# A change to a kernel

A Trainium2 kernel in Tile for eight cores. Each change is traced through the code before it is run; then its result is given, and at the end why.

## The inputs

From the reference program:

~~~python
kernel_name = 'mk_decoder_preln_d1_seqx_r4_a7534c'
~~~

The reference program's inputs, by name, type and shape, before any split over the cores:

~~~text
x: bfloat16 [16, 256, 512]
ctx_2048: bfloat16 [16, 256, 512]
mask_Bx1x2048_fk1: bfloat16 [16, 1, 512]
L0_attn_w_q: bfloat16 [512, 2048]
L0_attn_w_kv: bfloat16 [512, 1024]
L0_attn_w_dense: bfloat16 [2048, 512]
L0_xattn_Wq: bfloat16 [256, 256]
L0_xattn_bq: bfloat16 [256]
L0_xattn_Wk: bfloat16 [256, 256]
L0_xattn_bk: bfloat16 [256]
L0_xattn_Wv: bfloat16 [256, 256]
L0_xattn_bv: bfloat16 [256]
L0_ffn_Wg: bfloat16 [8, 512]
L0_ffn_W1: bfloat16 [8, 256, 512]
L0_ffn_W2: bfloat16 [8, 512, 256]
L0_ffn_W3: bfloat16 [8, 256, 512]
L0_ffn_bias: bfloat16 [8]
~~~

## The kernel

This version passes the check below.

~~~python
import concourse.bass as bass
import concourse.tile as tile
from concourse import mybir
BF = mybir.dt.bfloat16
HF = mybir.dt.float16
F32 = mybir.dt.float32
ALU = mybir.AluOpType
ACT = mybir.ActivationFunctionType
AX = mybir.AxisListType
CORES = ("core_a", "core_b", "hbm")
def input_shard_spec():
    return {
        "x": (CORES, None, None),
        "ctx_2048": (CORES, None, None),
        "mask_Bx1x2048_fk1": (CORES, None, None),
        "L0_ffn_W1": (CORES, None, None),
        "L0_ffn_W2": (CORES, None, None),
        "L0_ffn_W3": (CORES, None, None),
    }
def kernel(tc, ins, outs):
    nc = tc.nc
    out = outs[0]
    with (
        tc.sbuf_pool(name="const", bufs=1) as cp,
        tc.sbuf_pool(name="wts", bufs=1) as wtp,
        tc.sbuf_pool(name="heads", bufs=1) as hp,
        tc.sbuf_pool(name="work", bufs=2) as wp,
        tc.sbuf_pool(name="work1", bufs=1) as w1,
        tc.sbuf_pool(name="experts", bufs=1) as ep,
        tc.sbuf_pool(name="moe", bufs=3) as mp,
        tc.sbuf_pool(name="ptp", bufs=6) as ptp,
        tc.tile_pool(name="ps", bufs=3, space=bass.MemoryType.PSUM) as pp,
        tc.tile_pool(name="psx", bufs=1, space=bass.MemoryType.PSUM) as xp,
        tc.tile_pool(name="pss", bufs=1, space=bass.MemoryType.PSUM) as sp,
    ):
        with tc.block(schedule_with_timeline_sim=True):
            body(tc, nc, ins, out, cp, wtp, hp, wp, w1, ep, mp, ptp, pp, xp, sp)
def body(tc, nc, ins, out, cp, wtp, hp, wp, w1, ep, mp, ptp, pp, xp, sp):
    V, A, G, PE = nc.vector, nc.scalar, nc.gpsimd, nc.tensor
    def ps(shape, dt=F32, tag="a"):
        return (xp if tag == "x" else pp).tile(shape, dt, name="ps_" + tag, tag=tag)
    def xps(shape, dt=F32):
        return ps(shape, dt, tag="x")
    rot = [0, 0]
    def wide(shape, dt=F32):
        rot[0] += 1
        i = rot[0] % 6
        return ps(shape, dt) if i % 2 == 0 else sp.tile(shape, dt, name="sb", offset=i // 2 * 2048)
    def alt(shape, dt=F32):
        rot[1] += 1
        return xps(shape, dt) if rot[1] % 2 else sp.tile(shape, dt, name="sb", offset=6144)
    def tail(shape):
        rot[0] += 1
        i = rot[0] % 5
        return sp.tile(shape, F32, name="sb", offset=i * 2048) if i < 4 else ps(shape)
    def load(q, t, src, **kw):
        q.dma_start(out=t, in_=src, **kw)
    xs = [cp.tile([128, 512], BF, name=f"x_{i}") for i in range(4)]
    xr = ins["x"].rearrange("b (t p) h -> p (b t) h", p=128)
    wkv = wtp.tile([128, 4, 1024], BF, name="wkv", offset=16384)
    wkvr = ins["L0_attn_w_kv"].rearrange("(k p) e -> p k e", p=128)
    wq = wtp.tile([128, 4, 2048], BF, name="wq", offset=0)
    wqr = ins["L0_attn_w_q"].rearrange("(k p) e -> p k e", p=128)
    wd = cp.tile([128, 16, 512], BF, name="wd")
    wdr = ins["L0_attn_w_dense"].rearrange("(k p) e -> p k e", p=128)
    w13 = ep.tile([128, 4, 512], BF, name="w13", offset=0)
    w2n = ep.tile([128, 4, 256], BF, name="w2n", offset=4096)
    xw = cp.tile([128, 3, 2, 256], BF, name="xw")
    ctx = cp.tile([128, 4, 512], BF, name="ctx")
    bqk = cp.tile([128, 2, 2], BF, name="bqk")
    bv = cp.tile([128, 256], BF, name="bv")
    mk = cp.tile([128, 8], BF, name="mk")
    wg = cp.tile([8, 512], BF, name="wg")
    eb = cp.tile([128, 8], BF, name="eb")
    S, Q = nc.sync, nc.gpsimd
    warm = cp.tile([128, 512], BF, name="warm")
    V.memset(warm[:], 1.0)
    one = cp.tile([1, 1], F32, name="one")
    V.memset(one[:], 0.0)
    load(S, xs[0][:], xr[:, 0, :])
    load(nc.scalar, xs[1][:], xr[:, 1, :])
    A.activation(one[:], one[:], ACT.Exp)
    load(nc.scalar, bqk[:, 0, :], ins["L0_xattn_bq"].rearrange("(m p) -> p m", p=128), allow_slow_non_contiguous=True)
    load(nc.scalar, bqk[:, 1, :], ins["L0_xattn_bk"].rearrange("(m p) -> p m", p=128), allow_slow_non_contiguous=True)
    load(nc.scalar, bv[:], ins["L0_xattn_bv"][None, :].broadcast_to([128, 256]))
    load(nc.scalar, mk[:], ins["mask_Bx1x2048_fk1"].rearrange("b o (t p) -> p (b o t)", p=128), allow_slow_non_contiguous=True)
    load(nc.scalar, wg[:], ins["L0_ffn_Wg"][:, :])
    load(nc.scalar, eb[:], ins["L0_ffn_bias"][None, :].broadcast_to([128, 8]))
    load(S, wkv[:, :, 0:512], wkvr[:, :, 0:512])
    load(S, wkv[:, :, 512:1024], wkvr[:, :, 512:1024])
    for i in range(4):
        load(S, wq[:, :, i * 512:(i + 1) * 512], wqr[:, :, i * 512:(i + 1) * 512])
    for i in range(2):
        load(S, wd[:, i * 8:(i + 1) * 8, :], wdr[:, i * 8:(i + 1) * 8, :])
    load(S, ctx[:], ins["ctx_2048"].rearrange("b (t p) h -> p (b t) h", p=128))
    for i, n in enumerate(["L0_xattn_Wk", "L0_xattn_Wq", "L0_xattn_Wv"]):
        load(S, xw[:, (1, 0, 2)[i]], ins[n].rearrange("(t p) c -> p t c", p=128))
    for i in (2, 3):
        load(S, xs[i][:], xr[:, i, :])
    load(S, w13[:, 0:2, :], ins["L0_ffn_W1"].rearrange("e (t p) h -> p (e t) h", p=128))
    load(S, w13[:, 2:4, :], ins["L0_ffn_W3"].rearrange("e (t p) h -> p (e t) h", p=128))
    load(S, w2n[:], ins["L0_ffn_W2"].rearrange("e (t p) h -> p (e t) h", p=128))
    identb = cp.tile([128, 128], BF, name="identb")
    identh = cp.tile([128, 128], HF, name="identh")
    for t in (identb, identh):
        V.memset(t[:], 1.0)
        G.affine_select(out=t[:], in_=t[:], pattern=[[1, 128]], compare_op=ALU.is_equal, fill=0.0, base=0, channel_multiplier=-1)
    mhalf = cp.tile([128, 2], F32, name="mhalf")
    V.memset(mhalf[:], -0.5)
    p = xps([128, 512])
    for _ in range(9):
        PE.matmul(p[:], warm[:, 0:128], warm[:], start=True, stop=True)
    wed = nc.dram_tensor("wed", [8, 128, 3072], BF)
    def expert_prep():
        mine = ep.tile([128, 3, 1024], BF, name="mine", offset=6144)
        for j in range(2):
            for half in range(2):
                p = alt([128, 8, 128], BF)
                for i in range(4):
                    k, f = half * 2 + i // 2, i % 2
                    PE.transpose(p[:, i, :], w13[:, j * 2 + f, k * 128:(k + 1) * 128], identb[:])
                yield 0.3
                A.copy(mine[:, j, half * 512:(half + 1) * 512], p[:, 0:4, :].rearrange("p a b -> p (a b)"))
        p = alt([128, 8, 128], BF)
        for kf in range(2):
            for ht in range(4):
                PE.transpose(p[:, kf * 4 + ht, :], w2n[:, ht, kf * 128:(kf + 1) * 128], identb[:])
        A.copy(mine[:, 2, :], p[:].rearrange("p a b -> p (a b)"))
        with tc.collective(replica_groups=[list(range(8))], shared_outs=[wed[:]], sems=1) as cc:
            (recv,) = cc.sems
            n = cc.remote_dma_broadcast_einops(wed[:], mine[:].rearrange("p a f -> p (a f)"), remote_sem=recv, repeat="R p f -> S R p f")
            cc.wait_inc(recv, n, acquire=[wed[:]])
        yield 0.5
    def load_experts():
        we = []
        for e in range(8):
            if e < 4:
                t = ep.tile([128, 3, 1024], BF, name=f"we{e}", offset=e * 6144)
            else:
                t = wtp.tile([128, 3, 1024], BF, name=f"we{e}", offset=(e - 4) * 6144)
            nc.sync.dma_start(out=t[:].rearrange("p a f -> p (a f)"), in_=wed[e])
            we.append(t)
        return we
    xwT = cp.tile([128, 3, 2, 256], BF, name="xwT")
    wgT = cp.tile([128, 4, 8], HF, name="wgT")
    xk = cp.tile([128, 2, 2, 2, 512], HF, name="xk")
    xv = cp.tile([128, 2, 4, 16, 17], BF, name="xv")
    bqkf = cp.tile([128, 2, 2], F32, name="bqkf")
    mkf = cp.tile([128, 8], F32, name="mkf")
    ebf = cp.tile([128, 8], F32, name="ebf")
    eo = cp.tile([128, 2], F32, name="eo")
    kb = cp.tile([128, 2, 2], F32, name="kb")
    def cross_prep():
        with tc.issue_after(first[1].ins):
            consts()
        yield 0.1
        yield from cross_wts()
    first = []
    def consts():
        V.tensor_copy(bqkf[:], bqk[:])
        V.tensor_copy(mkf[:], mk[:])
        V.tensor_copy(ebf[:], eb[:])
        oddi = cp.tile([128, 2], mybir.dt.int32, name="oddi")
        G.iota(oddi[:], pattern=[[0, 2]], base=0, channel_multiplier=1)
        V.tensor_scalar(oddi[:], oddi[:], 16, None, op0=ALU.bitwise_and)
        V.tensor_scalar(eo[:, 1:2], oddi[:, 1:2], 1.0 / 16, None, op0=ALU.mult)
        V.tensor_scalar(eo[:, 0:1], oddi[:, 0:1], -1.0 / 16, 1.0, op0=ALU.mult, op1=ALU.add)
        for par in range(2):
            V.tensor_scalar(kb[:, :, par], bqkf[:, 1, :], eo[:, par:par + 1], None, op0=ALU.mult)
    def cross_wts():
        for i in range(3):
            p = alt([128, 8, 128], BF)
            for kc in range(2):
                for ot in range(2):
                    PE.transpose(p[:, kc * 2 + ot, :], xw[:, i, ot, kc * 128:(kc + 1) * 128], identb[:])
            yield 0.3
            A.copy(xwT[:, i].rearrange("p a b -> p (a b)"), p[:, 0:4, :].rearrange("p a b -> p (a b)"))
        p = alt([128, 8, 128], BF)
        for k in range(4):
            PE.transpose(p[:, k, 0:8], wg[:, k * 128:(k + 1) * 128], identb[0:8, 0:8])
        V.tensor_copy(wgT[:], p[:, 0:4, 0:8])
    def cross_kv(b, act=False):
        V.memset(xv[:, b, :, :, 16:17], 1.0)
        for m in range(2):
            p = alt([128, 512])
            for kc in range(2):
                PE.matmul(p[:], xwT[:, 1, kc, m * 128:(m + 1) * 128], ctx[:, b * 2 + kc, :], start=kc == 0, stop=kc == 1)
            yield 0.5
            for par in range(2):
                if act:
                    A.activation(xk[:, b, m, par, :], p[:], ACT.Identity, scale=eo[:, par:par + 1], bias=kb[:, m, par:par + 1])
                else:
                    V.tensor_scalar(xk[:, b, m, par, :], p[:], eo[:, par:par + 1], kb[:, m, par:par + 1], op0=ALU.mult, op1=ALU.add)
        for st in range(4):
            p = alt([128, 512])
            for kc in range(2):
                PE.matmul(p[:, 0:256], ctx[:, b * 2 + kc, st * 128:(st + 1) * 128], xwT[:, 2, kc, :], start=kc == 0, stop=kc == 1)
            yield 0.3
            V.tensor_tensor(xv[:, b, st, :, 0:16], p[:, 0:256].rearrange("p (h d) -> p h d", d=16), bv[:].rearrange("p (h d) -> p h d", d=16), op=ALU.add)
            G.tensor_scalar(xv[:, b, st], xv[:, b, st], mkf[:, b * 4 + st:b * 4 + st + 1], None, op0=ALU.mult)
    def layernorm(src, dst, tag):
        st6 = wp.tile([128, 6], F32, name=f"st6{tag}")
        mv = wp.tile([128, 2], F32, name=f"mv{tag}")
        ve = wp.tile([128, 1], F32, name=f"ve{tag}")
        rstd = wp.tile([128, 1], F32, name=f"rstd{tag}")
        V.bn_stats(st6[:], src)
        V.bn_aggr(mv[:], st6[:])
        V.tensor_scalar(ve[:], mv[:, 1:2], 1e-5, None, op0=ALU.add)
        G.tensor_tensor(rstd[:], ve[:], mhalf[:, 0:1], op=ALU.pow)
        return lambda: V.tensor_scalar(dst, src, mv[:, 0:1], rstd[:], op0=ALU.subtract, op1=ALU.mult)
    x1 = [[cp.tile([128, 512], F32, name=f"x1_{b}{t}") for t in range(2)] for b in range(2)]
    x2 = x1
    ob = xs
    sa_scale = 128.0 ** -0.5
    rall = cp.tile([128, 192], F32, name="rall")
    def safe_self_scores(g, qT, kT, P0, P1):
        for h in range(4):
            for t in range(2):
                p = ps([128, 256])
                PE.matmul(p[:], qT[:, h, t * 128:(t + 1) * 128], kT[:, g, :], start=True, stop=True)
                sc = wp.tile([128, 256], F32, name="sc_safe")
                V.tensor_scalar(sc[:], p[:], sa_scale, None, op0=ALU.mult)
                G.affine_select(out=sc[:], in_=sc[:], pattern=[[-1, 256]], compare_op=ALU.is_ge, fill=-1e30, base=t * 128, channel_multiplier=1)
                nm = wp.tile([128, 1], F32, name="nm_safe")
                V.reduce_max(nm[:], sc[:], axis=AX.X)
                V.tensor_scalar(nm[:], nm[:], -1.0, None, op0=ALU.mult)
                pr = wp.tile([128, 256], BF, name="pr_safe")
                A.activation(pr[:], sc[:], ACT.Exp, bias=nm[:])
                p = ps([128, 2, 128], BF)
                for s2 in range(t + 1):
                    PE.transpose(p[:, s2, :], pr[:, s2 * 128:(s2 + 1) * 128], identb[:])
                V.tensor_copy(P0[:, h, t * 128:(t + 1) * 128], p[:, 0, :])
                if t:
                    V.tensor_copy(P1[:, h, :], p[:, 1, :])
    sa = {}
    def self_kv(b, safe=False):
        pt = ps if safe else alt if b else wide
        xn = [wp.tile([128, 512], HF, name=f"xn{t}") for t in range(2)]
        scale = [layernorm(xs[b * 2 + t][:], xn[t][:], f"s{t}") for t in range(2)]
        xnT = wp.tile([128, 4, 256], HF, name="xnT")
        for t in range(2):
            scale[t]()
            p = pt([128, 4, 128], HF)
            for k in range(4):
                PE.transpose(p[:, k, :], xn[t][:, k * 128:(k + 1) * 128], identh[:])
            dst = xnT[:, :, t * 128:(t + 1) * 128]
            first.append(V.tensor_copy(dst, p[:]))
        yield 0.5
        kT = wp.tile([128, 4, 256], HF, name="kT")
        wk_, wv_ = wkv[:, :, 0:512], wkv[:, :, 512:1024]
        if safe:
            wk_, wv_ = ptp.tile([128, 4, 512], BF, name="PT")[:], ptp.tile([128, 4, 512], BF, name="PT")[:]
            load(S, wk_, wkvr[:, :, 0:512])
            load(S, wv_, wkvr[:, :, 512:1024])
        for g2 in range(2):
            p = pt([128, 2, 256])
            for g in range(2):
                e = (g2 * 2 + g) * 128
                for k in range(4):
                    PE.matmul(p[:, g, :], wk_[:, k, e:e + 128], xnT[:, k, :], start=k == 0, stop=k == 3)
            yield 1.0
            V.tensor_copy(kT[:, g2 * 2:g2 * 2 + 2, :], p[:])
        v = wp.tile([128, 2, 4, 129], BF, name="v")
        V.memset(v[:, :, :, 128:129], 1.0)
        for t in range(2):
            p = pt([128, 512])
            for k in range(4):
                PE.matmul(p[:], xnT[:, k, t * 128:(t + 1) * 128], wv_[:, k, :], start=k == 0, stop=k == 3)
            yield 1.0
            A.copy(v[:, t, :, 0:128], p[:].rearrange("p (g d) -> p g d", d=128))
        sa[b] = xnT, kT, v
    def self_attn(b, safe=False):
        pt = ps if b or safe else wide
        xnT, kT, v = sa[b]
        cT = []
        ctp = []
        def turn():
            g, cn = ctp.pop(0)
            p = pt([128, 2, 4, 128], HF)
            for t in range(2):
                for i in range(4):
                    PE.transpose(p[:, t, i, :], cn[:, t, i, :], identh[:])
            c = hp.tile([128, 2, 4, 128], HF, name=f"cT{g}", offset=8192 + g * 2048)
            V.tensor_copy(c[:], p[:])
            cT.append(c)
        def project(g):
            wq_ = wq[:, :, g * 512:(g + 1) * 512] if not safe else ptp.tile([128, 4, 512], BF, name="PT")[:]
            if safe:
                load(S, wq_, wqr[:, :, g * 512:(g + 1) * 512])
            qT = wp.tile([128, 4, 256], HF, name="qT")
            for h2 in range(2):
                p = pt([128, 2, 256])
                for h in range(2):
                    e = (h2 * 2 + h) * 128
                    for k in range(4):
                        PE.matmul(p[:, h, :], wq_[:, k, e:e + 128], xnT[:, k, :], start=k == 0, stop=k == 3)
                yield 1.0
                (A.copy if h2 else V.tensor_copy)(qT[:, h2 * 2:h2 * 2 + 2, :], p[:])
            return qT
        qT = yield from project(0)
        for g in range(4):
            cn = hp.tile([128, 2, 4, 128], HF, name=f"cn{g}", offset=g * 2048)
            P0 = wp.tile([128, 4, 256], BF, name="P0")
            P1 = wp.tile([128, 4, 128], BF, name="P1")
            if safe:
                safe_self_scores(g, qT, kT, P0, P1)
                if ctp:
                    turn()
            else:
                for h2 in range(2):
                    p = pt([128, 2, 256])
                    hs = slice(h2 * 2, h2 * 2 + 2)
                    PE.matmul(p[:], kT[:, g, 0:128], qT[:, hs, :], start=True, stop=True)
                    A.activation(P0[:, hs, :], p[:], ACT.Exp, scale=sa_scale)
                p = pt([128, 4, 128])
                PE.matmul(p[:], kT[:, g, 128:256], qT[:, :, 128:256], start=True, stop=True)
                yield 0.8
                A.activation(P1[:], p[:], ACT.Exp, scale=sa_scale)
                if ctp:
                    turn()
                    yield 0.6
                G.affine_select(out=P0[:, :, 0:128], in_=P0[:, :, 0:128], pattern=[[0, 4], [1, 128]], compare_op=ALU.is_ge, fill=0.0, base=0, channel_multiplier=-1)
                G.affine_select(out=P1[:], in_=P1[:], pattern=[[0, 4], [1, 128]], compare_op=ALU.is_ge, fill=0.0, base=0, channel_multiplier=-1)
            if g < 3:
                qT = yield from project(g + 1)
            for t in range(2):
                for h2 in range(2):
                    p = pt([128, 2, 129])
                    for h in range(2):
                        hh = h2 * 2 + h
                        PE.matmul(p[:, h, :], P0[:, hh, t * 128:(t + 1) * 128], v[:, 0, g, :], start=True, stop=t == 0)
                        if t == 1:
                            PE.matmul(p[:, h, :], P1[:, hh, :], v[:, 1, g, :], start=False, stop=True)
                    yield 0.25
                    c = b * 96 + g * 8 + t * 4 + h2 * 2
                    ri = rall[:, c:c + 2, None]
                    V.reciprocal(ri, p[:, :, 128:129])
                    V.tensor_tensor(cn[:, t, h2 * 2:h2 * 2 + 2, :], p[:, :, 0:128], ri.broadcast_to([128, 2, 128]), op=ALU.mult)
            ctp.append((g, cn))
        turn()
        yield 0.6
        for t in range(2):
            p = pt([128, 512])
            for k in range(16):
                PE.matmul(p[:], cT[k // 4][:, t, k % 4, :], wd[:, k, :], start=k == 0, stop=k == 15)
                if k % 4 == 3:
                    yield 1.0
            V.tensor_tensor(x1[b][t][:], p[:], xs[b * 2 + t][:], op=ALU.add)
    qs = {}
    def cross_q(b):
        xn = [wp.tile([128, 512], HF, name=f"xn{t}") for t in range(2)]
        scale = [layernorm(x1[b][t][:], xn[t][:], f"s{t}") for t in range(2)]
        q = qs[b] = wp.tile([128, 2, 512], HF, name="q")
        p = [ps([128, 512]) if b else sp.tile([128, 512], F32, name="sb", offset=m * 2048) for m in range(2)]
        for kc in range(2):
            scale[kc]()
            for m in range(2):
                PE.matmul(p[m][:], xwT[:, 0, kc, m * 128:(m + 1) * 128], xn[kc][:], start=kc == 0, stop=kc == 1)
        yield 1.0
        for m in range(2):
            V.tensor_scalar(q[:, m, :], p[m][:], bqkf[:, 0, m:m + 1], None, op0=ALU.add)
    def safe_cross_scores(b, m, par, q, negb, PT):
        for tt in range(4):
            s = sp.tile([128, 4, 512], F32, name="s", offset=0)
            for j in range(4):
                r = slice(j * 32, j * 32 + 32)
                PE.matmul(s[:, j, :], q[r, m, tt * 128:(tt + 1) * 128], xk[r, b, m, par, :], start=True, stop=True)
            pr = ptp.tile([128, 4, 512], BF, name="PT")
            for j2 in range(2):
                xs = ptp.tile([128, 2, 512], F32, name="PT")
                V.tensor_tensor(xs[:], s[:, j2 * 2:j2 * 2 + 2, :], negb[:, None, :].broadcast_to([128, 2, 512]), op=ALU.add)
                nm = wp.tile([128, 2], F32, name="nm_safe2")
                V.reduce_max(nm[:], xs[:], axis=AX.X)
                V.tensor_scalar(nm[:], nm[:], -0.25, None, op0=ALU.mult)
                for j in range(2):
                    A.activation(pr[:, j2 * 2 + j, :], xs[:, j, :], ACT.Exp, scale=0.25, bias=nm[:, j:j + 1])
            for st in range(4):
                p = ps([128, 4, 128], BF)
                for j in range(4):
                    PE.transpose(p[:, j, :], pr[:, j, st * 128:(st + 1) * 128], identb[:])
                V.tensor_copy(PT[st][:, :, tt * 128:(tt + 1) * 128], p[:])
    def cross_attn(b, safe=False):
        q = qs[b]
        if safe:
            negb = w1.tile([128, 512], BF, name="negb")
            load(S, negb[:], ins["mask_Bx1x2048_fk1"][b].broadcast_to([128, 512]))
            V.tensor_scalar(negb[:], negb[:], 1.0, 1e30, op0=ALU.subtract, op1=ALU.mult)
        on = [w1.tile([128, 4, 8, 16], HF, name=f"on{m}") for m in range(2)]
        def pv(m, par, PT):
            p = ps([128, 4, 4, 17], tag="x")
            for tt in range(4):
                for j in range(4):
                    for st in range(4):
                        PE.matmul(p[:, tt, j, :], PT[st][:, j, tt * 128:(tt + 1) * 128], xv[:, b, st, m * 8 + j * 2 + par, :], start=st == 0, stop=st == 3)
                yield 0.4
            ri = wp.tile([128, 4, 4, 1], F32, name="rix")
            c = b * 96 + 32 + m * 32 + par * 16
            rs = rall[:, c:c + 16].rearrange("p (a b) -> p a b", a=4)[:, :, :, None]
            if safe:
                V.tensor_scalar(rs, p[:, :, :, 16:17], 0.5, None, op0=ALU.max)
                V.reciprocal(rs, rs)
            else:
                V.reciprocal(rs, p[:, :, :, 16:17])
            V.tensor_tensor(ri[:], rs, mkf[:, b * 4:b * 4 + 4, None, None].broadcast_to([128, 4, 4, 1]), op=ALU.mult)
            for tt in range(4):
                ov = on[m][:, tt].rearrange("p (j r) d -> p j r d", j=4)[:, :, par, :]
                V.tensor_tensor(ov, p[:, tt, :, 0:16], ri[:, tt].broadcast_to([128, 4, 16]), op=ALU.mult)
        def finish(m):
            p = ps([128, 4, 128], HF, tag="x")
            for tt in range(4):
                PE.transpose(p[:, tt, :], on[m][:, tt].rearrange("p h d -> p (h d)"), identh[:])
            yield 0.3
            V.tensor_tensor(x2[b][m][:], p[:].rearrange("p a b -> p (a b)"), x1[b][m][:], op=ALU.add)
            if safe:
                yield from moe_prep(b, m)
            else:
                spawn(moe_prep(b, m))
                if b and m:
                    spawn(check_sums())
        prev = iter(())
        for m in range(2):
            for par in range(2):
                PT = []
                if safe:
                    PT = [ptp.tile([128, 4, 512], BF, name="PT") for st in range(4)]
                    safe_cross_scores(b, m, par, q, negb, PT)
                    yield from pv(m, par, PT)
                    if par:
                        yield from finish(m)
                    continue
                for st in range(4):
                    s = sp.tile([128, 4, 512], F32, name="s", offset=0)
                    for j in range(4):
                        r = slice(j * 32, j * 32 + 32)
                        PE.matmul(s[:, j, :], xk[r, b, m, par, st * 128:(st + 1) * 128], q[r, m, :], start=True, stop=True)
                    t = ptp.tile([128, 4, 512], BF, name="PT")
                    for h in ((slice(0, 2), slice(2, 4)) if b else (slice(0, 4),)):
                        A.activation(t[:, h, :], s[:, h, :], ACT.Exp, scale=0.25)
                    PT.append(t)
                    yield 1.2
                    for _ in range(2):
                        d = next(prev, None)
                        if d:
                            yield d
                yield from prev
                prev = chain(pv(m, par, PT), finish(m)) if par else pv(m, par, PT)
        done.add(f"w{b}")
        yield from prev
    routed = {}
    def moe_prep(b, t):
        xf = wp.tile([128, 512], F32, name="xf")
        layernorm(x2[b][t][:], xf[:], "m")()
        yield 1.5
        hi = wp.tile([128, 512], HF, name="hi")
        lo = wp.tile([128, 512], HF, name="lo")
        V.tensor_copy(hi[:], xf[:])
        V.tensor_tensor(lo[:], xf[:], hi[:], op=ALU.subtract)
        hl = mp.tile([128, 2, 4, 128], HF, name="hl")
        tag = "x" if t else "a"
        p = ps([128, 2, 4, 128], HF, tag)
        for i, src in enumerate((hi, lo)):
            for k in range(4):
                PE.transpose(p[:, i, k, :], src[:, k * 128:(k + 1) * 128], identh[:])
        yield 0.8
        V.tensor_copy(hl[:], p[:])
        p = ps([128, 8], tag=tag)
        for i in range(2):
            for k in range(4):
                PE.matmul(p[:], hl[:, i, k, :], wgT[:, k, :], start=i == 0 and k == 0, stop=i == 1 and k == 3)
        yield 0.3
        r = wp.tile([128, 8], F32, name="r")
        A.activation(r[:], p[:], ACT.Exp, scale=-1.0)
        V.tensor_scalar(r[:], r[:], 1.0, None, op0=ALU.add)
        V.reciprocal(r[:], r[:])
        sc = wp.tile([128, 8], F32, name="sc")
        V.tensor_tensor(sc[:], r[:], ebf[:], op=ALU.add)
        mx = wp.tile([128, 8], F32, name="mx")
        wsel = wp.tile([128, 8], F32, name="wsel")
        den = wp.tile([128, 1], F32, name="den")
        V.max(mx[:], sc[:])
        V.scalar_tensor_tensor(wsel[:], sc[:], mx[:, 1:2], r[:], op0=ALU.is_ge, op1=ALU.mult)
        V.reduce_sum(den[:], wsel[:], axis=AX.X)
        V.reciprocal(den[:], den[:])
        wh = wp.tile([128, 8], HF, name="wh")
        V.tensor_scalar(wh[:], wsel[:], den[:], 0.5, op0=ALU.mult, op1=ALU.mult)
        yield 1.8
        wbc = mp.tile([128, 8, 128], BF, name="wbc")
        for e4 in range(2):
            p = ps([128, 4, 128], tag=tag)
            for e in range(4):
                i = e4 * 4 + e
                PE.matmul(p[:, e, :], wh[:, i:i + 1].broadcast_to([128, 128]), identh[:], start=True, stop=True)
            yield 0.3
            (A.copy if b and t and e4 else V.tensor_copy)(wbc[:, e4 * 4:e4 * 4 + 4, :], p[:])
        routed[b, t] = hl, wbc
        done.add(f"p{b}{t}")
    def moe(b, t, safe=False):
        hl, wbc = routed[b, t]
        last = b == 1 and t == 1 and not safe
        acc = ps([128, 512])
        for e in range(8):
            p = tail([128, 2, 2, 128]) if "w1" in done and not safe else ps([128, 2, 2, 128])
            for j in range(2):
                for f in range(2):
                    for k in range(4):
                        c = k * 256 + f * 128
                        PE.matmul(p[:, j, f, :], we[e][:, j, c:c + 128], hl[:, 0, k, :], start=k == 0, stop=k == 3)
            yield 1.1
            th = wp.tile([128, 2, 128], F32, name="th")
            A.activation(th[:], p[:, 0], ACT.Tanh, scale=0.5)
            v = wp.tile([128, 2, 128], BF, name="vw")
            V.tensor_tensor(v[:], p[:, 1], wbc[:, e:e + 1, :].broadcast_to([128, 2, 128]), op=ALU.mult)
            u = wp.tile([128, 2, 128], BF, name="u")
            V.scalar_tensor_tensor(u[:], th[:], 1.0, p[:, 0], op0=ALU.add, op1=ALU.mult)
            gw = wp.tile([128, 2, 128], BF, name="gw", bufs=3)
            (G if "w1" in done and e % 2 == 0 and e < 6 and not safe else V).tensor_tensor(gw[:], u[:], v[:], op=ALU.mult)
            for f in range(2):
                PE.matmul(acc[:], gw[:, f, :], we[e][:, 2, f * 512:(f + 1) * 512], start=e == 0 and f == 0, stop=e == 7 and f == 1)
            yield 0.5
        if last:
            for i in range(2):
                hs = slice(i * 256, i * 256 + 256)
                V.tensor_tensor(ob[3][:, hs], acc[:, hs], x2[b][t][:, hs], op=ALU.add)
            send_last(ob[3][:])
        else:
            V.tensor_tensor(ob[b * 2 + t][:], acc[:], x2[b][t][:], op=ALU.add)
            send(b, t)
    flag = w1.tile([1, 1], mybir.dt.int32, name="flag")
    def check_sums():
        yield 10.0
        fine = w1.tile([128, 192], F32, name="fine")
        V.tensor_scalar(fine[:], rall[:], 1e-30, None, op0=ALU.is_ge)
        V.scalar_tensor_tensor(fine[:], rall[:], 1e15, fine[:], op0=ALU.is_le, op1=ALU.mult)
        cnt = w1.tile([128, 2], F32, name="cnt")
        V.memset(cnt[:, 1:2], 1.0)
        V.reduce_sum(cnt[:, 0:1], fine[:], axis=AX.X)
        p = ps([128, 1], tag="x")
        PE.matmul(p[0:1, :], cnt[:, 0:1], cnt[:, 1:2], start=True, stop=True)
        bad = w1.tile([1, 16], F32, name="bad")
        V.tensor_scalar(bad[:], p[0:1, 0:1].broadcast_to([1, 16]), 192.0 * 128 - 0.5, None, op0=ALU.is_lt)
        bads = w1.tile([1, 8, 16], F32, name="bads")
        with tc.collective(replica_groups=[list(range(8))], shared_outs=[bads[:]], sems=1) as cc:
            (recv,) = cc.sems
            n = cc.remote_dma_broadcast_einops(bads[:], bad[:], remote_sem=recv, repeat="R p f -> S p R f")
            cc.wait_inc(recv, n, acquire=[bads[:]])
        V.reduce_max(flag[:], bads[:].rearrange("p r f -> p (r f)"), axis=AX.X)
    outr = out.rearrange("(r b) (t p) h -> p r (b t) h", r=8, p=128)
    def send_last(ob, n=2):
        st = hp.tile([128, 4096], BF, name="stage", offset=8192)
        w = 512 // n
        parts = [st[:, i * 8 * w:(i + 1) * 8 * w] for i in range(n)]
        with tc.collective(replica_groups=[list(range(8))], shared_outs=[st[:]], sems=n) as cc:
            for i in range(n):
                m = cc.remote_dma_broadcast_einops(parts[i].rearrange("p (r f) -> p r f", r=8), ob[:, i * w:(i + 1) * w], remote_sem=cc.sems[i], repeat="R p f -> S p R f")
            for i in range(n):
                cc.wait_inc(cc.sems[i], m, acquire=[parts[i]])
                nc.sync.dma_start(out=outr[:, :, 3, i * w:(i + 1) * w], in_=parts[i].rearrange("p (r f) -> p r f", r=8))
    def send(b, t):
        st = hp.tile([128, 4096], BF, name="stage", offset=t * 8192)[:] if b else wd[:, t * 8:t * 8 + 8, :].rearrange("p a f -> p (a f)")
        with tc.collective(replica_groups=[list(range(8))], shared_outs=[st], sems=1) as cc:
            (recv,) = cc.sems
            n = cc.remote_dma_broadcast_einops(st.rearrange("p (r f) -> p r f", r=8), ob[b * 2 + t][:], remote_sem=recv, repeat="R p f -> S p R f")
            cc.wait_inc(recv, n, acquire=[st])
        nc.sync.dma_start(out=outr[:, :, b * 2 + t, :], in_=st.rearrange("p (r f) -> p r f", r=8))
    def drain(*gens, rate=(1.0, 1.0), start=(0.0, 0.0)):
        live = [[start[i], i, g] for i, g in enumerate(gens)]
        while live:
            cur = min(live)
            for g in spawned:
                live.append([cur[0], len(rate), g])
                rate = rate + (1.0,)
            spawned.clear()
            cur = min(live)
            try:
                d = next(cur[2])
                cur[0] = max([c[0] for c in live if c is not cur]) + 0.01 if d is None else cur[0] + d / rate[cur[1]]
            except StopIteration:
                live.remove(cur)
    done = set()
    spawned = []
    spawn = spawned.append
    def mark(name):
        done.add(name)
        yield 0.0
    def gate(name):
        while name not in done:
            yield None
    def chain(*gens):
        for g in gens:
            yield from g
    def later(*makers):
        for make in makers:
            yield from make()
    we = []
    def experts():
        we.extend(load_experts())
        yield 0.0
    drain(chain(self_kv(0), later(lambda: self_attn(0))), chain(cross_prep(), cross_kv(0, True), expert_prep(), self_kv(1), cross_kv(1, True)), start=(0.0, 8.0), rate=(1.0, 0.4))
    drain(
        chain(cross_q(0), later(lambda: cross_attn(0)), mark("x0"), experts(), gate("p00"), later(lambda: moe(0, 0)), gate("p01"), later(lambda: moe(0, 1)), gate("p10"), later(lambda: moe(1, 0))),
        chain(later(lambda: self_attn(1)), cross_q(1), gate("x0"), later(lambda: cross_attn(1))),
    )
    drain(moe(1, 1))
    rv = nc.values_load(flag[0:1, 0:1], min_val=0, max_val=1)
    with tc.If(rv > 0, preferred_fallthrough_block=False):
        for i in range(4):
            load(S, xs[i][:], xr[:, i, :])
        for b in range(2):
            load(S, wd[:], wdr)
            drain(self_kv(b, True))
            drain(self_attn(b, True))
            drain(cross_q(b))
            drain(cross_attn(b, True))
            for t in range(2):
                drain(moe(b, t, True))
~~~

## The check

Each version is built for the chip and then run in the instruction-level simulator with its race detector on. The run must end, and the outputs must be finite and agree with the reference within bounds. A version can fail by a data race, a semaphore race, a deadlock, NaN or inf, wrong values, a read of memory that it has not written, or a refusal by the build. The simulator fills memory that was never written with NaN and refuses most reads of bytes that still belong to an earlier tile. Tile gives a tile its slot at its first write; tiles of one tag take their slots in the order in which the code first writes them, while other ready work may be reordered; a deadlock over slots is found when the kernel is built.

## Change 1, to the kernel above

~~~diff
--- before.py
+++ after.py
@@ -41,7 +41,7 @@
         return (xp if tag == "x" else pp).tile(shape, dt, name="ps_" + tag, tag=tag)
     def xps(shape, dt=F32):
         return ps(shape, dt, tag="x")
-    rot = [0, 0]
+    rot = [0, 0, 0]
     def wide(shape, dt=F32):
         rot[0] += 1
         i = rot[0] % 6
@@ -49,6 +49,10 @@
     def alt(shape, dt=F32):
         rot[1] += 1
         return xps(shape, dt) if rot[1] % 2 else sp.tile(shape, dt, name="sb", offset=6144)
+    def probs():
+        rot[2] += 1
+        i = rot[2] % 10
+        return ptp.tile([128, 4, 512], BF, name="PT") if i < 6 else hp.tile([128, 4, 512], BF, name="PS", offset=(i - 6) * 4096)
     def tail(shape):
         rot[0] += 1
         i = rot[0] % 5
@@ -433,7 +437,7 @@
                     for j in range(4):
                         r = slice(j * 32, j * 32 + 32)
                         PE.matmul(s[:, j, :], xk[r, b, m, par, st * 128:(st + 1) * 128], q[r, m, :], start=True, stop=True)
-                    t = ptp.tile([128, 4, 512], BF, name="PT")
+                    t = probs()
                     for h in ((slice(0, 2), slice(2, 4)) if b else (slice(0, 4),)):
                         A.activation(t[:, h, :], s[:, h, :], ACT.Exp, scale=0.25)
                     PT.append(t)
~~~

### Trace

1. Hunks, in order.
 - `rot = [0, 0, 0]` adds a third counter.
 - `probs()` is new. Of every ten calls, six return a `ptp` tile named "PT", and four return an `hp` tile named "PS" at offset 0, 4096, 8192 or 12288, of 4·512·2 = 4096 bytes.
 - In the fast path of `cross_attn`, `t = probs()` replaces the "PT" tile. Shape and dtype are the same.

2. Counter. `rot[2]` becomes 1 before its first use, and `wide`, `alt` and `tail` still use indices 0 and 1 only. This cannot disturb their rotations.

3. Size and legality. The last PS tile ends at 12288 + 4096 = 16384. `cT3` already ends at 8192 + 3·2048 + 2048 = 16384, so `hp` does not grow. ScalarE writes bf16 in SBUF and PE reads it as the stationary operand in `pv`, as with PT. Both are legal.

4. Call numbers in `cross_attn(0)`.
 - m=0, par=0: calls 1–4, all PT.
 - m=0, par=1: call 5 is PT, call 6 PS@0, call 7 PS@4096, call 8 PS@8192.
 - m=1, par=0: call 9 is PS@12288, calls 10–12 PT.
 - m=1, par=1: calls 13–15 PT, call 16 PS@0.

 For b=1, calls 17–19 take 4096, 8192 and 12288. PT itself has six slots, and at most five of these tiles are open before call 10, so PT is not the tight place.

5. Who else holds those bytes? `cn{g}` sits at g·2048 and `cT{g}` at 8192 + g·2048, so PS@0 covers cn0 and cn1, and PS@8192 covers cT0 and cT1. The second `drain` runs `cross_attn(0)` beside `self_attn(1)`, which writes exactly these tiles. Question: can both finish?

6. Code order of `self_attn(1)`, from its yields (rate 1).
 - `project(0)` ends at 2.0; g=0 takes 0.8 + 2.0 + 4·0.25 and ends at 5.8.
 - g=1: 0.8, then `turn()` writes cT0 at 6.6; 0.6 and `project(2)` lead to 9.2; the first write of cn1 is at about 9.45; g=1 ends at 10.2.
 - g=2 ends at 14.6 (cT1 at 11.0), g=3 at 17.0, and the last `turn` yields until 17.6.
 - The dense loop has t=0 from 17.6 to 21.6 and opens t=1's `p = pt([128, 512])` at 21.6.

7. Code order of `cross_attn(0)`. `cross_q(0)` ends at 1.0. Calls 1–4 are at 1.0, 2.2, 3.4 and 4.6, call 5 at 5.8. With two 0.4 yields of `prev`, call 6 is at 7.8 and call 7 at 9.8; then call 8 is at 11.0 and call 9 at 12.2. `finish(0)` completes at 17.7 and spawns `moe_prep(0, 0)`, which starts no later than about 18.9. After its 1.5 yield it opens `p = ps([128, 2, 4, 128], HF, tag)` with tag "a" by about 20.4, before 21.6.

8. PS@8192 (call 8) follows cT0's write at 6.6. cT0 is read by `PE.matmul(p[:], cT[k // 4][:, t, k % 4, :], ...)` for t=0 and t=1, so its release needs the dense t=1 matmuls. The exp of call 8 must wait for them. That alone is only a stall; a cycle needs dense t=1 to wait on call 8.

9. It does. Dense t=1's `p` is tag "a" (`pt = ps` since b=1), and tag "a" tiles are first written in code order. The `moe_prep(0, 0)` tile of step 7 precedes it. That tile's transposes need hi/lo, hence `x2[0][0]`, hence `finish(0)`, hence `pv(0,1)`, which reads `PT[3]` = PS@8192. Cycle: PS@8192 → cT0 release → dense t=1 → `moe_prep` tile of "a" → `pv(0,1)` → PS@8192.

10. A second cycle, if overlapping offsets are taken in code order. PS@0 (7.8) precedes cn1's first write (9.45), so cn1 waits for `pv(0,1)`. That again waits on PS@8192 and cT0. The dense work comes after cn1's four "a" tiles, which with three slots cannot drain while cn1 is blocked. Could PS@8192 take its bytes ahead of cT0 and escape? cT0's chain is far earlier in code and does not depend on call 8, so this is not to be expected.

11. Races and stale data. Overlapping tiles are serialised by slot release, so the conflict shows as waiting rather than as an unordered access. For b=1, the `stage` tiles of `send(1, t)` come later and are not reached.

12. Weighing. The cycle through cT0 and tag "a" holds on the printed order of first writes and comes before any result is computed. The forecast is a slot deadlock found while the kernel is built.

Verdict before the run: it deadlocks (chance of passing: 8 in 100).

### Result

The version deadlocked.

~~~text
concourse.bass_interp.DeadlockException: Deadlock detected!
Tile we4_1653 (needed by I-1654, InstDMACopy from kernel.py::145) is waiting for a slot of tag 'offset=0 bytes=6144 bufs=1 align_bytes=32' of pool 'wts' (bufs=1); live tiles on the bytes of that tag's free slots: wq_133.
Tile we5_1655 (needed by I-1656, InstDMACopy from kernel.py::145) is waiting for a slot of tag 'offset=6144 bytes=6144 bufs=1 align_bytes=32' of pool 'wts' (bufs=1); live tiles on the bytes of that tag's free slots: wq_133.
Tile we6_1657 (needed by I-1658, InstDMACopy from kernel.py::145) is waiting for a slot of tag 'offset=12288 bytes=6144 bufs=1 align_bytes=32' of pool 'wts' (bufs=1); live tiles on the bytes of that tag's free slots: wq_133.
Tile ps_a_1083 (needed by I-1084, InstMatmult from kernel.py::335) is waiting for a slot of tag 'a' of pool 'ps' (bufs=3); all of that tag's slots are held by ps_a_1043, ps_a_1064, ps_a_1069.
Tile cn1_934 (needed by I-1063, InstTensorTensor from kernel.py::342) is waiting for a slot of tag 'offset=2048 bytes=2048 bufs=1 align_bytes=32' of pool 'heads' (bufs=1); live tiles on the bytes of that tag's free slots: PS_1014.
Tile s_1139 (needed by I-1140, InstMatmult from kernel.py::439) is waiting for a slot of tag 'offset=0 bytes=8192 bufs=1 align_bytes=32' of pool 'pss' (bufs=1); all of that tag's slots are held by s_1120.
If the tiles on a line above must be live at the same time, raise bufs= for their tag or give some of them another tag.
If tiles on the same bytes must be live at the same time, give one of them other bytes, for example with offset= or a larger ring window.
Core 0, ins I-1085, InstMatmult from kernel.py::337 deadlocked waiting for instruction I-1084, InstMatmult from kernel.py::335 to start in instruction I-1085
Core 0, ins I-1086, InstMatmult from kernel.py::335 deadlocked waiting for instruction I-1085, InstMatmult from kernel.py::337 to start in instruction I-1086
[cut]
~~~

## Trying a fix

Steps 9 and 10 found it: the message's `PS_1014`, the offset-0 tile of call 6, keeps `cn1_934` (bytes 2048 on) waiting, while call 8 needs cT0's bytes. `heads` is free for probabilities only after `self_attn(1)`, so the borrowing belongs to b=1.

~~~diff
--- before.py
+++ after.py
@@ -50,6 +50,6 @@
         rot[1] += 1
         return xps(shape, dt) if rot[1] % 2 else sp.tile(shape, dt, name="sb", offset=6144)
-    def probs():
-        rot[2] += 1
+    def probs(b):
+        rot[2] += b
         i = rot[2] % 10
         return ptp.tile([128, 4, 512], BF, name="PT") if i < 6 else hp.tile([128, 4, 512], BF, name="PS", offset=(i - 6) * 4096)
@@ -438,5 +438,5 @@
                         r = slice(j * 32, j * 32 + 32)
                         PE.matmul(s[:, j, :], xk[r, b, m, par, st * 128:(st + 1) * 128], q[r, m, :], start=True, stop=True)
-                    t = probs()
+                    t = probs(b)
                     for h in ((slice(0, 2), slice(2, 4)) if b else (slice(0, 4),)):
                         A.activation(t[:, h, :], s[:, h, :], ACT.Exp, scale=0.25)
~~~

For b=0 the counter stays 0, so only PT tiles come. For b=1, calls 6 to 9 and 16 take PS after `self_attn(1)` has written and read every cn and cT tile. Call 16 reuses offset 0 after `pv(0, 1)`. The pool still ends at 16384. The new risk is `stage` at offset 0, but `send(1, 0)` follows three `moe` passes and should come after call 16's reads. Chance of passing: 88 in 100.

The patched version passed the check.

The run confirms the forecast that the build ends and the check passes; the patched version was not run on a chip. The patch cures the fault. It gives up the five PS tiles of b=0, and b=1 takes five (calls 6 to 9 and 16 of the new count) where change 1 would have taken seven (calls 17 to 19 and 26 to 29). "free for probabilities only after `self_attn(1)`" is too wide: offset 12288 lies free until cT2's first write, and no run tried call 9 there alone. Nor does a pass show that `send(1, 0)` comes after call 16's reads.

## Why change 1 failed

The deciding rule is Tile's order for tiles placed by offset: where they overlap, first writes stay in program order, and each waits for the last use of the tiles written earlier on its bytes. So call 8 cannot take cT0's bytes early, and cn1 cannot pass call 6. The circle closes because `pv(0, 1)` reads the tiles of both calls, and cT0's last reads, in the dense product of t=1, come behind work that needs cn1. Before the change, `cross_attn` used no `hp` bytes, so neither wait existed.

On a chip. The build stops while the instructions are being ordered, so no program exists and nothing reaches a chip.

The trace in hindsight. The forecast was right. Step 10 decided it: PS@0 first, cn1 later, four "a" tiles against three slots, as the message shows. More "a" slots alone would not open the circle, since the dense product also reads cT1, which is copied from cn1. Steps 9 and 12 put the `moe_prep(0, 0)` route first; the message shows no such tile, so that route was not seen in the run. Recounted times agree: call 6 at 7.8, cn1 at 9.45, call 8 at 11.0. Step 10's "if overlapping offsets are taken in code order" is settled: they are. The patched version has neither cycle, since for b=0 `probs(b)` returns only PT tiles.

To carry over. When a change parks tiles on fixed offsets that a second interleaved generator also writes, list each overlapping pair in code order and check that the earlier tile's last read does not depend on work behind the later tile.
